# A change to a kernel

A Trainium2 kernel in raw Bass. Each change is traced through the code before it is run; then its result is given, and at the end why.

## The inputs

From the reference program:

~~~python
kernel_name = 'mk_xattn_seq_d2_seqx_r8_3dee25'
~~~

The reference program's inputs, by name, type and shape:

~~~text
x: float32 [2, 512, 128]
ctx_1024: float32 [2, 77, 128]
L0_xattn_ln1_g: float32 [128]
L0_xattn_ln1_b: float32 [128]
L0_xattn_ln2_g: float32 [128]
L0_xattn_ln2_b: float32 [128]
L0_xattn_ln3_g: float32 [128]
L0_xattn_ln3_b: float32 [128]
L0_xattn_a1_wq: float32 [128, 128]
L0_xattn_a1_wk: float32 [128, 128]
L0_xattn_a1_wv: float32 [128, 128]
L0_xattn_a1_wo: float32 [128, 128]
L0_xattn_a1_bo: float32 [128]
L0_xattn_a2_wq: float32 [128, 128]
L0_xattn_a2_wk: float32 [128, 128]
L0_xattn_a2_wv: float32 [128, 128]
L0_xattn_a2_wo: float32 [128, 128]
L0_xattn_a2_bo: float32 [128]
L0_xattn_ff_w1: float32 [128, 1024]
L0_xattn_ff_b1: float32 [1024]
L0_xattn_ff_w2: float32 [512, 128]
L0_xattn_ff_b2: float32 [128]
L0_xattn_d_q1: float32 [1]
L0_xattn_d_k1: float32 [1]
L0_xattn_d_v1: float32 [1]
L0_xattn_d_w1: float32 [1]
L0_xattn_d_q2: float32 [1]
L0_xattn_d_k2: float32 [1]
L0_xattn_d_v2: float32 [1]
L0_xattn_d_w2: float32 [1]
L1_xattn_W_qkv: float32 [128, 384]
L1_xattn_W_self_out: float32 [128, 128]
L1_xattn_W_q: float32 [128, 128]
L1_xattn_W_kv: float32 [128, 256]
L1_xattn_W_cross_out: float32 [128, 128]
L1_xattn_W1: float32 [128, 512]
L1_xattn_b1: float32 [512]
L1_xattn_W2: float32 [512, 128]
L1_xattn_b2: float32 [128]
L1_xattn_ln1_scale: float32 [128]
L1_xattn_ln1_bias: float32 [128]
L1_xattn_ln2_scale: float32 [128]
L1_xattn_ln2_bias: float32 [128]
L1_xattn_ln3_scale: float32 [128]
L1_xattn_ln3_bias: float32 [128]
~~~

## The kernel

This version passes the check below. Parts that the changes do not touch are left out, as marked.

~~~python
import struct
from contextlib import ExitStack
import concourse.bass as bass
from concourse import mybir
F32 = mybir.dt.float32
BF16 = mybir.dt.bfloat16
FP16 = mybir.dt.float16
ALU = mybir.AluOpType
ACT = mybir.ActivationFunctionType
AX = mybir.AxisListType
P = 128
B, N, M = 2, 512, 77
H, DH = 16, 8
NB = N // P
F1 = 1024
F2 = 512
NC = F2 // P
VE = DH + 1
SCALE = float(DH) ** -0.5
EPS0, EPS1 = 1e-5, 1e-6
RND = 1.5 * 2.0 ** 23
H16 = 1024.0
BIG = 1.0e30
PARTS = 3
NSH = PARTS
USED = NSH + PARTS * PARTS * DH
ROWS = 96
ONES2 = struct.unpack("<f", struct.pack("<HH", 0x3F80, 0x3F80))[0]
HW = 5 * N // 2
KOFF = [0, N, 2 * N, N + 384]
GH = 4
LN_NAMES = ["L0_xattn_ln1_g", "L0_xattn_ln1_b", "L0_xattn_ln2_g", "L0_xattn_ln2_b", "L0_xattn_ln3_g", "L0_xattn_ln3_b",
            "L1_xattn_ln1_scale", "L1_xattn_ln1_bias", "L1_xattn_ln2_scale", "L1_xattn_ln2_bias",
            "L1_xattn_ln3_scale", "L1_xattn_ln3_bias"]
VROWS = len(LN_NAMES) + F1 // P + F2 // P
COL_B1_0 = len(LN_NAMES)
COL_B1_1 = COL_B1_0 + F1 // P
SCALARS = ["L0_xattn_d_q1", "L0_xattn_d_k1", "L0_xattn_d_v1", "L0_xattn_d_w1",
           "L0_xattn_d_q2", "L0_xattn_d_k2", "L0_xattn_d_v2", "L0_xattn_d_w2"]
SQUARE = ["L0_xattn_a1_wq", "L0_xattn_a1_wk", "L0_xattn_a1_wv", "L0_xattn_a1_wo",
          "L0_xattn_a2_wq", "L0_xattn_a2_wk", "L0_xattn_a2_wv", "L0_xattn_a2_wo",
          "L1_xattn_W_self_out", "L1_xattn_W_q", "L1_xattn_W_cross_out"]
BIASES = ["L0_xattn_a1_bo", "L0_xattn_a2_bo", "L0_xattn_ff_b2", "L1_xattn_b2"]
def build(nc, ins, out, stop=99):
    ctx = ExitStack()
    with ctx:
        def sb(name, shape, dt=F32):
            return ctx.enter_context(nc.sbuf_tensor(name, shape, dt))
        def sem(name):
            return ctx.enter_context(nc.semaphore(name))
# ... lines 51 to 60 left out
        identb = sb("identb", [P, P], BF16)
        mask_qk = sb("mask_qk", [P, P], BF16)
# ... lines 63 to 88 left out
        q_st = sb("q_st", [ROWS, B * H * N], BF16)
        k_st = sb("k_st", [P, B * H * N], BF16)
# ... lines 91 to 127 left out
        pt1 = arena[:].rearrange("p (r g n) -> p r g n", r=2, g=GH)
# ... lines 129 to 131 left out
        ps = ctx.enter_context(nc.psum_tensor("ps", [P, 8, N], F32))
        scr_q = nc.dram_tensor("scr_q", [B, PARTS, PARTS, P, N], BF16, kind="Internal").ap()
        scr_k = nc.dram_tensor("scr_k", [B, PARTS, P, N], BF16, kind="Internal").ap()
        scr_m = nc.dram_tensor("scr_m", [B, PARTS * H, N], BF16, kind="Internal").ap()
# ... lines 136 to 158 left out
        f_mm, f_act, f_mul, f_out, g_mm, g_act, g_out = (sem("f_" + n) for n in
            ["mm", "act", "mul", "out", "mm1", "act1", "out1"])
        s_hi, s_r, s_mid, s_lo, s_v, s_rows, y_q, s_w = (sem("s_" + n) for n in
            ["hi", "r", "mid", "lo", "v", "rows", "yq", "w"])
        s_scr, k_scr = ([sem(n + str(b)) for b in range(B)] for n in ["s_scr", "k_scr"])
        s_stk = {n + str(b): sem("s_stk_" + n + str(b)) for n in "qk" for b in range(B)}
        m_scores, m_max, m_chain, m_parts, m_T, m_Ts, m_scr, m_row = (sem("m_" + n) for n in
            ["scores", "max", "chain", "parts", "T", "Ts", "scr", "row"])
        p_scores, p_exp, p_pv, p_ox, p_T, p_rec, p_norm = (sem("p_" + n) for n in
            ["scores", "exp", "pv", "ox", "T", "rec", "norm"])
        stored = sem("stored")
        block = ctx.enter_context(nc.Block())
        def tok(b):
            return slice(NB * b, NB * b + NB)
        def feat(b):
            return slice(N * b, N * b + N)
        def bank16(k):
            return ps[:, k, :].bitcast(FP16)
        @block.sync
        def _(sp):
# ... lines 179 to 192 left out
            sp.dma_start(ffw2[:], ins["L0_xattn_ff_w2"].rearrange("(c p) n -> p c n", p=P)).then_inc(ld["ff"], 16)
            for b in range(B if stop > 2 else 0):
                sp.wait_ge(s_lo, 2 * b + 1)
                for t in range(PARTS):
# ... lines 197 to 199 left out
                sp.wait_ge(s_rows, 1)
                sp.dma_start(q_st[NSH:USED, b * H * N:(b + 1) * H * N],
                             scr_q[b].rearrange("t r (d h) n -> (t r d) (h n)", d=DH)).then_inc(s_stk["q%d" % b], 16)
            for b in range(B if stop > 2 else 0):
                sp.wait_ge(m_Ts, b + 1)
                sp.dma_start(scr_m[b], nmT[:]).then_inc(m_scr, 16)
                sp.wait_ge(m_scr, 16 * (b + 1))
                sp.dma_start(q_st[0:PARTS, b * H * N:(b + 1) * H * N].rearrange("t (h n) -> t h n", h=H),
                             scr_m[b].rearrange("(t h) n -> t h n", t=PARTS)).then_inc(m_row, 16)
            sp.wait_ge(res_ready, B * 6 if stop > 5 else B * (stop + 1))
            sp.dma_start(out.rearrange("b (n p) d -> p (b n) d", p=P), x[:]).then_inc(stored, 16)
            sp.wait_ge(stored, 16)
        @block.gpsimd
        def _(pool):
            pool.memset(ident[:], 0.0).then_inc(consts_pool, 1)
            pool.memset(neghalf[:], -0.5).then_inc(consts_pool, 1)
            pool.memset(ones_row[:], 1.0).then_inc(consts_pool, 1)
            pool.memset(mask_qk[:], 0.0).then_inc(consts_pool, 1)
            pool.memset(mask_kq[:], 0.0).then_inc(consts_pool, 1)
            pool.memset(headmask[:], 1.0).then_inc(consts_pool, 1)
# ... lines 220 to 222 left out
            pool.affine_select(out=ident[:], in_=ident[:], compare_op=ALU.not_equal, fill=1.0, base=0,
                               pattern=[[-1, P]], channel_multiplier=1).then_inc(consts_pool, 1)
            pool.affine_select(out=mask_qk[:], in_=mask_qk[:], compare_op=ALU.is_ge, fill=-BIG, base=0,
                               pattern=[[-1, P]], channel_multiplier=1).then_inc(consts_pool, 1)
            pool.affine_select(out=mask_kq[:], in_=mask_kq[:], compare_op=ALU.is_ge, fill=-BIG, base=0,
# ... lines 228 to 233 left out
            pool.tensor_copy(ident16[:], ident[:]).then_inc(consts_pool, 1)
            pool.tensor_copy(identb[:], ident[:]).then_inc(consts_pool, 1)
            def rstd_of(g):
                b = g % B
                pool.wait_ge(ln_var, g + 1)
                pool.tensor_tensor(rstd[:, tok(b)], vareps[:, tok(b)], neghalf[:], ALU.pow).then_inc(ln_rstd, 1)
            def quantise(i, r, j):
                u = 2 * i + j
                pool.wait_ge(a_rec, u + 1)
                if not (isinstance(i, int) and i < 1):
                    pool.wait_ge(a_quant, u - 1)
                pool.nop(nofuse=True)
                pool.tensor_scalar(prec[:, j, :], rsum[:, j, :], rscal[:, 3:4], None, ALU.mult).then_inc(a_scaled, 1)
                pool.wait_ge(a_scaled, u + 1)
                if not (isinstance(i, int) and i < 2):
                    pool.wait_ge(a_T, u - 3)
                pool.nop(nofuse=True)
                for q in range(2):
                    w = pool.tensor_scalar(p16[:, r, j, q, :], pexp[:, j, q, :], prec[:, j, q:q + 1], H16,
# ... lines 253 to 255 left out
            rstd_of(1)
            pool.memset(q_st[:].bitcast(F32), 0.0).then_inc(s_rows, 1)
            for i in range(2):
                for j in range(2):
# ... lines 260 to 268 left out
            def normalise(v, r):
                pool.wait_ge(x_chain, 3 * v + 3)
                if not (isinstance(v, int) and v == 0):
                    pool.wait_ge(x_16, v)
                pool.nop(nofuse=True)
                pool.tensor_tensor(xn, xpr[r], xrec[:, r, :].unsqueeze(2).to_broadcast([P, H, M]), ALU.mult)\
                    .then_inc(x_norm, 1)
# ... lines 276 to 286 left out
            pool.tensor_copy(wqk.rearrange("p (w d h) -> p w d h", w=2, d=DH),
                             wqkv[:, 0:2 * P].rearrange("p (w h d) -> p w d h", w=2, d=DH)).then_inc(s_w, 1)
            pool.memset(k_st[0:NSH, :].bitcast(F32), ONES2).then_inc(s_rows, 1)
            if stop < 3:
                return
# ... lines 292 to 302 left out
        def _(act):
# ... lines 304 to 316 left out
            def norm_out(g):
                s, b = g // B, g % B
                act.wait_ge(ln_T, g + 1)
                if g == 0:
                    act.wait_ge(consts_dve, 5)
                nc.scalar.activation(nT[:, feat(b)], ps[:, 4 * b, :], ACT.Identity,
                                     bias=cols[:, 2 * s + 1:2 * s + 2], scale=cols[:, 2 * s:2 * s + 1])\
                    .then_inc(ln_out, 1)
            def out_T(g):
                b = g % B
                act.wait_ge(o_T, g + 1)
                nc.scalar.activation(oT[:, feat(b)], ps[:, 4 * b, :], ACT.Copy).then_inc(o_Ts, 1)
# ... lines 329 to 332 left out
            def exps(i, j):
                u = 2 * i + j
                act.wait_ge(a_bias, u + 1)
                if not (isinstance(i, int) and i == 0):
                    act.wait_ge(a_quant, u - 1)
                for q in range(2):
                    nc.scalar.activation(pexp[:, j, q, :], ps[:, 2 * j + q, :], ACT.Exp,
                                         bias=nbias[:, j, q:q + 1], scale=lgs[:, 0:1],
                                         accum_out=psums[:, j, q:q + 1]).then_inc(a_exp, 1)
            def mask_k1(i):
                nc.scalar.activation(k_st[:, bass.ds((H + i) * N, N)], ki[:, feat(1)], ACT.Copy,
                                     scale=headmask[:, bass.ds(i, 1)]).then_inc(a_mask1, 1)
            for j in range(2):
                exps(0, j)
# ... lines 347 to 361 left out
            def cross_exp(v, r):
                act.wait_ge(x_sub, v + 1)
                if not (isinstance(v, int) and v < 2):
                    act.wait_ge(x_norm, v - 1)
                nc.scalar.activation(xpr[r], xs, ACT.Exp, scale=lgs[:, 1:2]).then_inc(x_exp, 1)
            def cross_16(v):
                act.wait_ge(x_norm, v + 1)
                if not (isinstance(v, int) and v == 0):
                    act.wait_ge(x_T, v)
                nc.scalar.activation(x16[:], xn, ACT.Copy, bias=H16).then_inc(x_16, 1)
# ... lines 372 to 376 left out
                cross_16(2 * k - 1)
                cross_exp(2 * k + 1, 1)
                cross_16(2 * k)
            cross_16(B * NB - 1)
            out_T(2)
            out_T(3)
            if stop < 2:
                return
            norm_out(4)
            norm_out(5)
            for b in range(B):
                for c in range(NC):
                    n = NC * b + c
                    act.wait_ge(f_mm, n + 1)
                    if n >= 2:
                        act.wait_ge(f_mul, n - 1)
                    nc.scalar.activation(gact[:, c % 2, :], ps[:, 4 * b + 2 * (c % 2), :], ACT.Gelu,
                                         bias=cols[:, COL_B1_0 + NC + c:COL_B1_0 + NC + c + 1]).then_inc(f_act, 1)
            if stop < 3:
                return
            norm_out(6)
            norm_out(7)
            for b in range(B):
                for w, dst in enumerate([qp[b], kp[b]]):
                    n = 2 * b + w
                    act.wait_ge(proj_done, 8 + 3 * b + w + 1)
                    nc.scalar.activation(dst[:, 0, :], ps[:, 4 * b + 1 + w, :], ACT.Copy).then_inc(s_hi, 1)
                    act.wait_ge(s_r, n + 1)
                    nc.scalar.activation(dst[:, 1, :], res[:, w, :], ACT.Copy).then_inc(s_mid, 1)
            act.wait_ge(a_pv, 2 * B * H)
            for b in range(B):
                act.wait_ge(s_lo, 2 * b + 2)
                act.dma_start(scr_k[b].rearrange("r p n -> p r n"), kp[b]).then_inc(k_scr[b], 16)
            for b in range(B):
                act.wait_ge(k_scr[b], 16)
                for t in range(PARTS):
                    at = NSH + PARTS * t * DH
                    act.dma_start(k_st[at:at + PARTS * DH, b * H * N:(b + 1) * H * N],
                                  scr_k[b].rearrange("r (d h) n -> (r d) (h n)", d=DH)).then_inc(s_stk["k%d" % b], 16)
            def shift_rows(b):
                act.wait_ge(m_T, b + 1)
                if b == 1:
                    act.wait_ge(m_scr, 16)
                nc.scalar.activation(nmT[:], ps[0:PARTS * H, 0, :].bitcast(BF16)[:, 0:N], ACT.Copy).then_inc(m_Ts, 1)
            def exp_T(i, g, group, r):
                act.wait_ge(p_scores, 2 * i + 1)
                if g == 0 and not (isinstance(group, int) and group < 2):
                    act.wait_ge(p_pv, group - 1)
                nc.scalar.activation(pt1[:, r, g, 0:2 * N], ps[:, 2:4, :], ACT.Exp, scale=SCALE).then_inc(p_exp, 1)
                act.wait_ge(p_scores, 2 * i + 2)
                nc.scalar.activation(pt1[:, r, g, 2 * N:HW], ps[:, 4, 0:N // 2], ACT.Exp, scale=SCALE)\
                    .then_inc(p_exp, 1)
            def copy_out(group, r):
                act.wait_ge(p_pv, group + 1)
                if not (isinstance(group, int) and group == 0):
                    act.wait_ge(p_T, group)
                nc.scalar.activation(ox[:], ps[:, 5 + r, :], ACT.Copy).then_inc(p_ox, 1)
            def exp_group(group, r):
                for g in range(GH):
                    exp_T(GH * group + g, g, group, r)
                    if g == 1 and not (isinstance(group, int) and group == 0):
                        copy_out(group - 1, 1 - r)
            shift_rows(0)
            exp_group(0, 0)
            exp_group(1, 1)
            exp_group(2, 0)
            exp_group(3, 1)
            shift_rows(1)
            with act.Fori(B, 2 * B) as k:
                exp_group(2 * k, 0)
                exp_group(2 * k + 1, 1)
            copy_out(2 * GH - 1, 1)
            out_T(4)
            out_T(5)
            if stop < 4:
                return
            norm_out(8)
            norm_out(9)
            for b in range(B):
                act.wait_ge(proj_done, 14 + b + 1)
                nc.scalar.activation(gact[:, b, :], ps[:, 4 * b + 1, :], ACT.Copy).then_inc(y_q, 1)
            def cross1_exp(v, r):
                act.wait_ge(y_sub, v + 1)
                if not (isinstance(v, int) and v < 2):
                    act.wait_ge(y_T, 4 * v - 4)
                nc.scalar.activation(xpr[r], xs, ACT.Exp, scale=SCALE).then_inc(y_exp, 1)
            def cross1_copy(v):
                if not (isinstance(v, int) and v == 0):
                    act.wait_ge(y_pv, v)
                for k in range(4):
                    act.wait_ge(y_T, 4 * v + k + 1)
                    nc.scalar.activation(xpT1[:, GH * k * P:GH * (k + 1) * P], ps[0:M, 4 + k % 2, :], ACT.Copy)\
                        .then_inc(y_evac, 1)
            def cross1_ox(v):
                act.wait_ge(y_pv, v + 1)
                if not (isinstance(v, int) and v == 0):
                    act.wait_ge(y_oT, v)
                nc.scalar.activation(ox[:], ps[:, 6, :], ACT.Copy).then_inc(y_ox, 1)
# ... lines 475 to 503 left out
        def _(pe):
            mm = nc.tensor.matmul
            pe.wait_ge(consts_pool, 15)
            pe.wait_ge(ld["rows"], 16 * (len(LN_NAMES) + 2))
            pe.wait_ge(ld["scal"], 16 * 8)
            pe.wait_ge(ld["ctx"], 16)
            pe.transpose(ps[:, 6, 0:VROWS], vrows[:], ident[0:VROWS, 0:VROWS])
            mm(ps[:, 6, 64:72], ones_row[:], scal_row[:], start=True, stop=True).then_inc(cols_ps, 1)
            for b in range(B):
                t = pe.transpose(ps[:, 7, M * b:M * b + M], ctx_tok[:, b, :], ident[0:M, 0:M])
            t.then_inc(ctx_T, 1)
            def norm_T(g):
                b = g % B
                pe.wait_ge(ln_xhat, g + 1)
                for n in range(NB):
                    t = pe.transpose(ps[:, 4 * b, n * P:(n + 1) * P], xhat[:, NB * b + n, :], ident[:])
                t.then_inc(ln_T, 1)
            def project(b, bank, w):
                return mm(ps[:, bank, :], w, nT[:, feat(b)], start=True, stop=True)
            def project_tok(b, bank, w):
                for n in range(NB):
                    t = mm(ps[:, bank, n * P:(n + 1) * P], nT[:, N * b + n * P:N * b + (n + 1) * P], w,
                           start=True, stop=True)
                return t
            def out_T(g):
                b = g % B
                if g < 4:
                    pe.wait_ge(o_tok, g + 1)
                elif g < 6:
                    pe.wait_ge(p_norm, GH * (b + 1))
                else:
                    pe.wait_ge(y_norm, NB * (b + 1))
                for n in range(NB):
                    t = pe.transpose(ps[:, 4 * b, n * P:(n + 1) * P], otok[:, b, n * P:(n + 1) * P], ident[:])
                t.then_inc(o_T, 1)
            def out_proj(g, w):
                b = g % B
                pe.wait_ge(o_Ts, g + 1)
                for n in range(NB):
                    t = mm(ps[:, 4 * b + 1, n * P:(n + 1) * P], oT[:, N * b + n * P:N * b + (n + 1) * P], w,
                           start=True, stop=True)
                t.then_inc(o_wo, 1)
            norm_T(0)
# ... lines 547 to 556 left out
            def scores(u):
                i, j = u // 2, u % 2
                b = i // H
                if i < H:
                    pe.wait_ge(a_mask, i + 1)
                else:
                    pe.wait_ge(a_mask1, i - H + 1)
                for q in range(2):
                    if u >= 2:
                        pe.wait_ge(a_exp, 2 * u + q - 3)
                    at = b * N + (2 * j + q) * P
                    mm(ps[:, 2 * j + q, :], qi[:, at:at + P], k_st[:, i * N:(i + 1) * N],
                       start=True, stop=True).then_inc(a_scores, 1)
            def transposes(u):
                i, j = u // 2, u % 2
                pe.wait_ge(a_quant, u + 1)
                if u >= 2:
                    pe.wait_ge(a_evac, u - 1)
                for q in range(2):
                    for k in range(NB):
                        at = (q * NB + k) * P
                        t = pe.transpose(bank16(4 + j)[:, at:at + P], p16[:, i % 2, j, q, k * P:(k + 1) * P],
                                         ident16[:])
                t.then_inc(a_T, 1)
            def pv(u):
                i, j = u // 2, u % 2
                b, h = i // H, i % H
                pe.wait_ge(a_evac, u + 1)
                for q in range(2):
                    for k in range(NB):
                        at = (2 * j + q) * P + h * DH
                        w = (NB * b + k) * P + h * DH
                        t = mm(ps[:, 6 + b, at:at + DH], pT[:, j, q, k, :], vi[:, w:w + DH],
                               start=(k == 0), stop=(k == NB - 1))
                t.then_inc(a_pv, 1)
            pe.wait_ge(quantised, 6)
            if stop > 0:
                pe.wait_ge(ld["w_a2"], 48)
                pe.wait_ge(ld["l1a"], 16 * 5)
                mm(ps[:, 7, 0:B * M], wsq[SQUARE[5]][:], ctxT[:], start=True, stop=True)
                for b in range(B):
                    mm(ps[0:M, 7, 256 + b * P:256 + (b + 1) * P], ctxT[:, b * M:(b + 1) * M], wsq[SQUARE[6]][:],
                       start=True, stop=True)
                mm(ps[:, 6, 0:B * M], wkv[:, 0:P], ctxT[:], start=True, stop=True)
                for b in range(B):
                    t = mm(ps[0:M, 6, 256 + b * P:256 + (b + 1) * P], ctxT[:, b * M:(b + 1) * M], wkv[:, P:2 * P],
                           start=True, stop=True)
                t.then_inc(c_ready, 1)
            UNITS = 2 * B * H
            for u in range(UNITS + 4):
                if u < UNITS:
                    scores(u)
                if 3 <= u < UNITS + 3:
                    transposes(u - 3)
                if u == 4 and stop > 0:
                    pe.wait_ge(c_kv, 4)
                if u >= 4:
# ... lines 614 to 627 left out
            def cross_scores(v):
                if v:
                    pe.wait_ge(x_sub, v)
                for k in range(4):
                    t = mm(ps[:, k, 0:HM4], qi[:, v * P:(v + 1) * P],
                           k2bd[:, v // NB, 4 * k:4 * k + 4, :], start=True, stop=True)
                t.then_inc(x_scores, 1)
            def cross_T(v):
                pe.wait_ge(x_16, v + 1)
                if v:
                    pe.wait_ge(x_evac, v)
                for h in range(H):
                    t = pe.transpose(bank16(4 + h // 8)[0:M, (h % 8) * P:(h % 8 + 1) * P], x16[:, h, :], ident16[:])
                t.then_inc(x_T, 1)
            def cross_pv(v):
                pe.wait_ge(x_evac, v + 1)
                for h in range(H):
                    at = (v % NB) * P + h * DH
                    t = mm(ps[:, 6 + v // NB, at:at + DH], xpT[:, h * P:(h + 1) * P],
                           v2i[:, v // NB, h * DH:(h + 1) * DH], start=True, stop=True)
                t.then_inc(x_pv, 1)
            pe.wait_ge(c_bd, 2)
            pe.wait_ge(quantised, 8)
            for v in range(B * NB + 3):
                if v < B * NB:
                    cross_scores(v)
                if v >= 3:
                    cross_pv(v - 3)
                if 2 <= v < B * NB + 2:
                    cross_T(v - 2)
            out_T(2)
            out_T(3)
            out_proj(2, wsq[SQUARE[7]][:])
            out_proj(3, wsq[SQUARE[7]][:])
            if stop < 2:
                return
            norm_T(4)
            norm_T(5)
            pe.wait_ge(ld["ff"], 32)
            for b in range(B):
                pe.wait_ge(ln_out, 4 + b + 1)
                for c in range(NC):
                    n = NC * b + c
                    if c >= 2:
                        pe.wait_ge(f_mul, n - 1)
                    mm(ps[:, 4 * b + 2 * (c % 2), :], ffw1[:, F2 + c * P:F2 + (c + 1) * P], nT[:, feat(b)],
                       start=True, stop=True)
                    mm(ps[:, 4 * b + 2 * (c % 2) + 1, :], ffw1[:, c * P:(c + 1) * P], nT[:, feat(b)],
                       start=True, stop=True).then_inc(f_mm, 1)
            def second_product(b, w):
                for n in range(NB):
                    for c in range(NC):
                        t = mm(ps[:, 4 * b, n * P:(n + 1) * P], gg[:, c, N * b + n * P:N * b + (n + 1) * P], w[:, c, :],
                               start=(c == 0), stop=(c == NC - 1))
                return t
            for b in range(B):
                pe.wait_ge(f_mul, NC * (b + 1))
                second_product(b, ffw2).then_inc(f_out, 1)
            if stop < 3:
                return
            norm_T(6)
            norm_T(7)
            pe.wait_ge(s_w, 1)
            for b in range(B):
                pe.wait_ge(ln_out, 6 + b + 1)
                for w in range(2):
                    project(b, 4 * b + 1 + w, wqk[:, w * P:(w + 1) * P]).then_inc(proj_done, 1)
                project_tok(b, 4 * b + 3, wqkv[:, 2 * P:3 * P]).then_inc(proj_done, 1)
            def max_scores(i):
                for q in range(NB):
                    n = (q + 1) * P
                    if NB * i + q >= 2:
                        pe.wait_ge(m_max, NB * i + q - 1)
                    mm(ps[:, q % 2, 0:n], q_st[:, i * N + q * P:i * N + n], k_st[0:ROWS, i * N:i * N + n],
                       start=True, stop=False)
                    mm(ps[:, q % 2, q * P:n], identb[:], mask_qk[:], start=False, stop=True).then_inc(m_scores, 1)
            def shift_T(b):
                pe.wait_ge(m_parts, b + 1)
                for q in range(NB):
                    t = pe.transpose(ps[0:PARTS * H, 0, :].bitcast(BF16)[:, q * P:(q + 1) * P],
                                     nmp[:, q].rearrange("p t h -> p (t h)"), identb[:])
                t.then_inc(m_T, 1)
            def scores_T(i):
                for k in (0, 1, 3, 2):
                    n = N - k * P
                    if i:
                        pe.wait_ge(p_exp, 2 * i - (0 if k == 2 else 1))
                    bank, at = 2 + KOFF[k] // N, KOFF[k] % N
                    mm(ps[:, bank, at:at + n], k_st[0:ROWS, i * N + k * P:i * N + (k + 1) * P],
                       q_st[:, i * N + k * P:(i + 1) * N], start=True, stop=False)
                    t = mm(ps[:, bank, at:at + P], identb[:], mask_kq[:], start=False, stop=True)
                    if k >= 2:
                        t.then_inc(p_scores, 1)
            def pv1(group):
                b, r = group // GH, group % 2
                pe.wait_ge(p_exp, 2 * GH * (group + 1))
                if group >= 2:
                    pe.wait_ge(p_ox, group - 1)
                for k in range(NB):
                    for g in range(GH):
                        w = (NB * b + k) * H * VE + ((group % GH) * GH + g) * VE
                        t = mm(ps[32 * g:32 * g + 32, 5 + r, k * P:N], v1[:, w:w + 32],
                               pt1[:, r, g, KOFF[k]:KOFF[k] + N - k * P],
                               start=(k == 0), stop=(k == NB - 1), skip_group_check=True)
                t.then_inc(p_pv, 1)
            def out_T1(group):
                pe.wait_ge(p_ox, group + 1)
                if group:
                    pe.wait_ge(p_norm, group)
                for q in range(NB):
                    t = pe.transpose(ps[:, 7, q * P:(q + 1) * P], ox[:, q * P:(q + 1) * P], ident[:])
                t.then_inc(p_T, 1)
            pe.wait_ge(s_v, 2)
            pe.wait_ge(s_lo, 4)
            pe.wait_ge(s_rows, 2)
            pe.wait_ge(s_stk["q0"], 16)
            pe.wait_ge(s_stk["k0"], 16 * PARTS)
            for i in range(H):
                max_scores(i)
            shift_T(0)
            pe.wait_ge(s_stk["q1"], 16)
            pe.wait_ge(s_stk["k1"], 16 * PARTS)
            pe.wait_ge(m_Ts, 1)
            for i in range(B * H):
                if i < H:
                    max_scores(i + H)
                if i == 0:
                    pe.wait_ge(m_row, 16)
                if i == H:
                    shift_T(1)
                    pe.wait_ge(m_row, 32)
                scores_T(i)
                if i % GH == 0 and i:
                    pv1(i // GH - 1)
                if i % GH == 2 and i > GH:
                    out_T1(i // GH - 1)
            pv1(B * GH - 1)
            out_T1(B * GH - 1)
            out_T(4)
            out_T(5)
            out_proj(4, wsq[SQUARE[8]][:])
            out_proj(5, wsq[SQUARE[8]][:])
            if stop < 4:
                return
            norm_T(8)
            norm_T(9)
            for b in range(B):
                pe.wait_ge(ln_out, 8 + b + 1)
                project(b, 4 * b + 1, wsq[SQUARE[9]][:]).then_inc(proj_done, 1)
            def cross1_scores(v):
                if v:
                    pe.wait_ge(y_sub, v)
                for k in range(4):
                    t = mm(ps[:, k, 0:HM4], gact[:, v // NB, (v % NB) * P:(v % NB + 1) * P],
                           k1bd[:, v // NB, 4 * k:4 * k + 4, :], start=True, stop=True)
                t.then_inc(y_scores, 1)
            def cross1_T(v):
                pe.wait_ge(y_exp, v + 1)
                for k in range(4):
                    if v or k >= 2:
                        pe.wait_ge(y_evac, 4 * v + k - 1)
                    for g in range(GH):
                        t = pe.transpose(ps[0:M, 4 + k % 2, g * P:(g + 1) * P], xpr[v % 2][:, GH * k + g, :], ident[:])
                    t.then_inc(y_T, 1)
            def cross1_pv(v):
                pe.wait_ge(y_evac, 4 * v + 4)
                if v:
                    pe.wait_ge(y_ox, v)
                for k in range(4):
                    for g in range(GH):
                        h = 4 * k + g
                        w = ((v // NB) * H + h) * VE
                        t = mm(ps[32 * g:32 * g + 32, 6, k * P:(k + 1) * P], v1x[:, w:w + 32],
                               xpT1[:, h * P:(h + 1) * P], start=True, stop=True,
                               skip_group_check=True)
                t.then_inc(y_pv, 1)
            def cross1_oT(v):
                pe.wait_ge(y_ox, v + 1)
                if v:
                    pe.wait_ge(y_norm, v)
                for k in range(4):
                    t = pe.transpose(ps[:, 7, k * P:(k + 1) * P], ox[:, k * P:(k + 1) * P], ident[:])
                t.then_inc(y_oT, 1)
# ... lines 811 to 830 left out
            for b in range(B):
                pe.wait_ge(ln_out, 10 + b + 1)
                for c in range(NC):
                    mm(ps[:, 4 * b + c, :], w1[:, c * P:(c + 1) * P], nT[:, feat(b)], start=True, stop=True)\
                        .then_inc(g_mm, 1)
            for b in range(B):
# ... lines 837 to 839 left out
        def _(dve):
# ... lines 841 to 843 left out
            def constants():
                dve.wait_ge(cols_ps, 1)
                nc.vector.tensor_copy(cols[:], ps[:, 6, 0:VROWS]).then_inc(consts_dve, 1)
                nc.vector.tensor_copy(scal[:], ps[:, 6, 64:72]).then_inc(consts_dve, 1)
                dve.wait_ge(consts_dve, 2)
                nc.vector.reciprocal(rscal[:], scal[:]).then_inc(consts_dve, 1)
                nc.vector.scalar_tensor_tensor(out=lgs[:], in0=sv[:, 0, :], scalar=SCALE, in1=sv[:, 1, :],
                                               op0=ALU.mult, op1=ALU.mult).then_inc(consts_dve, 1)
                tt(ods[:], sv[:, 2, :], sv[:, 3, :], ALU.mult).then_inc(consts_dve, 1)
                dve.wait_ge(consts_dve, 5)
            def norm_stats(g, eps):
                b = g % B
                if g < B:
                    dve.wait_ge(ld["x%d" % b], 16)
                else:
                    dve.wait_ge(res_ready, g - B + 1)
                for n in range(NB):
# ... lines 861 to 868 left out
            def norm_apply(g):
                b = g % B
                dve.wait_ge(ln_rstd, g + 1)
                for n in range(NB):
                    k = NB * b + n
                    t = ts(xhat[:, k, :], x[:, k, :], mv[:, k, 0:1], rstd[:, k:k + 1], ALU.subtract, ALU.mult)
                t.then_inc(ln_xhat, 1)
            def quantise(src, dst, r, rows, n):
                ts(qt[0:rows, 0:n], src, r, RND, ALU.mult, ALU.add).then_inc(qchain, 1)
                link_count[0] += 1
                dve.wait_ge(qchain, link_count[0])
                ts(qt2[0:rows, 0:n], qt[0:rows, 0:n], RND - 128.0, RND + 127.0, ALU.max, ALU.min).then_inc(qchain, 1)
                link_count[0] += 1
                dve.wait_ge(qchain, link_count[0])
                return ts(dst, qt2[0:rows, 0:n], RND, None, ALU.subtract)
            def residual(b, bank_view):
                return tt(x[:, tok(b), :], bank_view, x[:, tok(b), :], ALU.add).then_inc(res_ready, 1)
            def add_bias(b, name, norms, count):
                dve.wait_ge(ln_xhat, norms)
                bc = bias_bc[name][:].unsqueeze(1).to_broadcast([P, NB, P])
                tt(x[:, tok(b), :], x[:, tok(b), :], bc, ALU.add).then_inc(c_dve, 1)
                dve.wait_ge(c_dve, count)
# ... lines 891 to 900 left out
            for h in range(H):
                ts(k_st[:, h * N:(h + 1) * N], ki[:, feat(0)], headmask[:, h:h + 1], None, ALU.mult)\
                    .then_inc(a_mask, 1)
            if stop > 0:
# ... lines 905 to 919 left out
            def row_max(i, j):
                dve.wait_ge(a_scores, 4 * i + 2 * j + 2)
                nc.vector.tensor_reduce(nmax[:, j, :], ps[:, 2 * j:2 * j + 2, :], AX.X, ALU.max, negate=True)\
                    .then_inc(a_max, 1)
            def row_bias(i, j):
                dve.wait_ge(a_max, 2 * i + j + 1)
                if not (isinstance(i, int) and i == 0):
                    dve.wait_ge(a_exp, 4 * i + 2 * j - 2)
                ts(nbias[:, j, :], nmax[:, j, :], lgs[:, 0:1], None, ALU.mult).then_inc(a_bias, 1)
            def row_rec(i, j):
                dve.wait_ge(a_exp, 4 * i + 2 * j + 2)
                if not (isinstance(i, int) and i == 0):
                    dve.wait_ge(a_scaled, 2 * i + j - 1)
                nc.vector.reciprocal(rsum[:, j, :], psums[:, j, :]).then_inc(a_rec, 1)
            def evacuate(i, j):
                dve.wait_ge(a_T, 2 * i + j + 1)
                if not (isinstance(i, int) and i == 0):
                    dve.wait_ge(a_pv, 2 * i + j - 1)
                ts(pT[:, j], bank16(4 + j), H16, 255.0, ALU.subtract, ALU.min).then_inc(a_evac, 1)
            def step(i, full=True):
                row_max(i, 0)
                row_rec(i - 1, 1)
                row_bias(i, 0)
                if full:
                    evacuate(i - 2, 1)
                row_max(i, 1)
                row_rec(i, 0)
                row_bias(i, 1)
                evacuate(i - 1, 0)
# ... lines 949 to 952 left out
            row_bias(0, 1)
            step(1, False)
            step(2)
            with dve.Fori(3, B * H) as i:
# ... lines 957 to 979 left out
            def heads4(t):
                return t.rearrange("p (k h) m -> p k h m", k=4)
            def bc(t):
                return t[:].rearrange("p (k h) -> p k h", k=4).unsqueeze(3).to_broadcast([P, 4, 4, M])
            def shifted(v, scores_sem, max_sem, exp_sem, sub_sem):
                dve.wait_ge(scores_sem, v + 1)
                nc.vector.tensor_reduce(xmax[:].rearrange("p (k h) -> p k h", k=4), s_view, AX.X, ALU.max)\
                    .then_inc(max_sem, 1)
                dve.wait_ge(max_sem, v + 1)
                if not (isinstance(v, int) and v == 0):
                    dve.wait_ge(exp_sem, v)
                tt(heads4(xs), s_view, bc(xmax), ALU.subtract).then_inc(sub_sem, 1)
            def cross_rec(v, r):
                dve.wait_ge(x_exp, v + 1)
                nc.vector.tensor_reduce(xsum[:], xpr[r], AX.X, ALU.add).then_inc(x_chain, 1)
                dve.wait_ge(x_chain, 3 * v + 1)
                ts(xtmp[:], xsum[:], scal[:, 7:8], None, ALU.mult).then_inc(x_chain, 1)
                dve.wait_ge(x_chain, 3 * v + 2)
                if not (isinstance(v, int) and v < 2):
                    dve.wait_ge(x_norm, v - 1)
                nc.vector.reciprocal(xrec[:, r, :], xtmp[:]).then_inc(x_chain, 1)
            def cross_evac(v):
                dve.wait_ge(x_T, v + 1)
                if not (isinstance(v, int) and v == 0):
                    dve.wait_ge(x_pv, v)
                ts(xpT.rearrange("m (k n) -> m k n", k=2), ps[0:M, 4:6, :].bitcast(FP16), H16, 255.0,
                   ALU.subtract, ALU.min).then_inc(x_evac, 1)
            def cross_step(v, r, full=True):
                shifted(v, x_scores, x_max, x_exp, x_sub)
                cross_rec(v - 1, 1 - r)
                if full:
                    cross_evac(v - 2)
            shifted(0, x_scores, x_max, x_exp, x_sub)
            cross_step(1, 1, False)
            cross_step(2, 0)
            cross_step(3, 1)
# ... lines 1016 to 1022 left out
            for b in range(B):
                ts(otok[:, b, :], ps[:, 6 + b, :], ods[:, 1:2], None, ALU.mult).then_inc(o_tok, 1)
            for b in range(B):
                dve.wait_ge(o_wo, 2 + b + 1)
                residual(b, ps[:, 4 * b + 1, :])
            if stop < 2:
                return
            norm_stats(4, EPS0)
            norm_stats(5, EPS0)
            norm_apply(4)
            norm_apply(5)
            add_bias(0, BIASES[2], 5, 5)
            add_bias(1, BIASES[2], 6, 6)
            for b in range(B):
                for c in range(NC):
                    dve.wait_ge(f_act, NC * b + c + 1)
                    nc.vector.scalar_tensor_tensor(out=gg[:, c, feat(b)], in0=ps[:, 4 * b + 2 * (c % 2) + 1, :],
                                                   scalar=cols[:, COL_B1_0 + c:COL_B1_0 + c + 1],
                                                   in1=gact[:, c % 2, :], op0=ALU.add, op1=ALU.mult)\
                        .then_inc(f_mul, 1)
            for b in range(B):
                dve.wait_ge(f_out, b + 1)
                residual(b, ps[:, 4 * b, :])
            if stop < 3:
                return
            norm_stats(6, EPS1)
            norm_stats(7, EPS1)
            norm_apply(6)
            norm_apply(7)
            for b in range(B):
                for w, dst in enumerate([qp[b], kp[b]]):
                    n = 2 * b + w
                    dve.wait_ge(s_hi, n + 1)
                    tt(res[:, w, :], ps[:, 4 * b + 1 + w, :], dst[:, 0, :], ALU.subtract).then_inc(s_r, 1)
                    dve.wait_ge(s_mid, n + 1)
                    tt(dst[:, 2, :], res[:, w, :], dst[:, 1, :], ALU.subtract).then_inc(s_lo, 1)
                dve.wait_ge(proj_done, 8 + 3 * b + 3)
                nc.vector.tensor_copy(v1[:, NB * H * VE * b:NB * H * VE * (b + 1)]
                                      .rearrange("p (r e) -> p r e", e=VE)[:, :, 0:DH],
                                      ps[:, 4 * b + 3, :].rearrange("p (r e) -> p r e", e=DH)).then_inc(s_v, 1)
            nmflat = nm[:].rearrange("p b n -> p (b n)")
            def max1(i, b):
                for q in range(NB):
                    dve.wait_ge(m_scores, NB * i + q + 1)
                    nc.vector.tensor_reduce(nmflat[:, bass.ds(i + (NB - 1) * H * b + H * q, 1)],
                                            ps[:, q % 2, 0:(q + 1) * P], AX.X, ALU.max, negate=True).then_inc(m_max, 1)
            def shift_parts(b):
                src = nm[:, b].rearrange("p (q h) -> p q h", q=NB)
                r = nm_r[:, b].rearrange("p (q h) -> p q h", q=NB)
                dve.wait_ge(m_max, NB * H * (b + 1))
                if b == 1:
                    dve.wait_ge(m_T, 1)
                nc.vector.tensor_copy(nmp[:, :, 0, :], src).then_inc(m_chain, 1)
                dve.wait_ge(m_chain, 3 * b + 1)
                tt(r, src, nmp[:, :, 0, :], ALU.subtract).then_inc(m_chain, 1)
                dve.wait_ge(m_chain, 3 * b + 2)
                nc.vector.tensor_copy(nmp[:, :, 1, :], r).then_inc(m_chain, 1)
                dve.wait_ge(m_chain, 3 * b + 3)
                tt(nmp[:, :, 2, :], r, nmp[:, :, 1, :], ALU.subtract).then_inc(m_parts, 1)
            o4 = ps[:, 7, :].rearrange("p (q g e) -> p q g e", q=4, e=32)
            grec4 = grec[:].rearrange("p (q g) -> p q g", q=4)
            def group_out(group, b):
                dve.wait_ge(p_T, group + 1)
                nc.vector.reciprocal(grec4, o4[:, :, :, DH]).then_inc(p_rec, 1)
                dve.wait_ge(p_rec, group + 1)
                dst = otok[:, b, :].rearrange("p (q r) -> p q r", q=NB)
                at = (group - b * GH) * GH * DH
                tt(dst[:, :, bass.ds(at, GH * DH)].rearrange("p q (g e) -> p q g e", e=DH), o4[:, :, :, 0:DH],
                   grec4.unsqueeze(3).to_broadcast([P, NB, GH, DH]), ALU.mult).then_inc(p_norm, 1)
            with dve.Fori(0, H) as i:
                max1(i, 0)
            shift_parts(0)
            with dve.Fori(H, H + GH) as i:
                max1(i, 1)
            with dve.Fori(1, GH) as k:
                for g in range(GH):
                    max1(GH * k + g + H, 1)
                group_out(k - 1, 0)
            shift_parts(1)
            group_out(GH - 1, 0)
            with dve.Fori(GH, B * GH) as k:
                group_out(k, 1)
            for b in range(B):
                dve.wait_ge(o_wo, 4 + b + 1)
                residual(b, ps[:, 4 * b + 1, :])
            if stop < 4:
                return
            norm_stats(8, EPS1)
            norm_stats(9, EPS1)
            norm_apply(8)
            norm_apply(9)
            oflat = otok[:].rearrange("p b n -> p (b n)")
            def cross1_out(v):
                dve.wait_ge(y_oT, v + 1)
                nc.vector.reciprocal(grec4, o4[:, :, :, DH]).then_inc(y_rec, 1)
                dve.wait_ge(y_rec, v + 1)
                tt(oflat[:, bass.ds(v * P, P)].rearrange("p (k g e) -> p k g e", k=4, e=DH), o4[:, :, :, 0:DH],
                   grec4.unsqueeze(3).to_broadcast([P, 4, GH, DH]), ALU.mult).then_inc(y_norm, 1)
            def cross1_step(v):
                shifted(v, y_scores, y_max, y_exp, y_sub)
                if not (isinstance(v, int) and v < 4):
                    cross1_out(v - 4)
            shifted(0, y_scores, y_max, y_exp, y_sub)
# ... lines 1126 to 1145 left out
_INS = ["x", "ctx_1024"] + LN_NAMES + SCALARS + SQUARE + BIASES + [
    "L0_xattn_ff_w1", "L0_xattn_ff_b1", "L0_xattn_ff_w2", "L1_xattn_W_qkv", "L1_xattn_W_kv",
    "L1_xattn_W1", "L1_xattn_b1", "L1_xattn_W2"]
STOP = 5
def kernel(**inputs):
    import numpy as _np
    import concourse.bacc as _bacc
    from concourse.bass_utils import run_bass_kernel_spmd as _run
    nc = _bacc.Bacc("TRN2", target_bir_lowering=False, num_devices=1)
    arrays, args = {}, {}
    for name in _INS:
        a = _np.ascontiguousarray(inputs[name])
        arrays[f"in_{name}"] = a
        args[name] = nc.dram_tensor(f"in_{name}", a.shape, mybir.dt.from_np(a.dtype), kind="ExternalInput").ap()
    out = nc.dram_tensor("out_x", (B, N, P), F32, kind="ExternalOutput").ap()
# ... lines 1161 to 1164 left out
~~~

## The check

Each version is built for the chip and then run in the instruction-level simulator with its race detector on. The run must end, and the outputs must be finite and agree with the reference within bounds. A version can fail by a data race, a semaphore race, a deadlock, NaN or inf, wrong values, a read of memory that it has not written, or a refusal by the build. The simulator fills memory that was never written with NaN and refuses most reads of bytes that still belong to an earlier tile.

## Change 1, to the kernel above

~~~diff
--- before.py
+++ after.py
@@ -419,11 +419,13 @@
                     act.wait_ge(m_scr, 16)
                 nc.scalar.activation(nmT[:], ps[0:PARTS * H, 0, :].bitcast(BF16)[:, 0:N], ACT.Copy).then_inc(m_Ts, 1)
             def exp_T(i, g, group, r):
-                act.wait_ge(p_scores, 2 * i + 1)
                 if g == 0 and not (isinstance(group, int) and group < 2):
                     act.wait_ge(p_pv, group - 1)
-                nc.scalar.activation(pt1[:, r, g, 0:2 * N], ps[:, 2:4, :], ACT.Exp, scale=SCALE).then_inc(p_exp, 1)
-                act.wait_ge(p_scores, 2 * i + 2)
+                act.wait_ge(p_scores, 3 * i + 1)
+                nc.scalar.activation(pt1[:, r, g, 0:N], ps[:, 2, :], ACT.Exp, scale=SCALE).then_inc(p_exp, 1)
+                act.wait_ge(p_scores, 3 * i + 2)
+                nc.scalar.activation(pt1[:, r, g, N:2 * N], ps[:, 3, :], ACT.Exp, scale=SCALE).then_inc(p_exp, 1)
+                act.wait_ge(p_scores, 3 * i + 3)
                 nc.scalar.activation(pt1[:, r, g, 2 * N:HW], ps[:, 4, 0:N // 2], ACT.Exp, scale=SCALE)\
                     .then_inc(p_exp, 1)
             def copy_out(group, r):
@@ -693,34 +695,35 @@
                 for w in range(2):
                     project(b, 4 * b + 1 + w, wqk[:, w * P:(w + 1) * P]).then_inc(proj_done, 1)
                 project_tok(b, 4 * b + 3, wqkv[:, 2 * P:3 * P]).then_inc(proj_done, 1)
-            def max_scores(i):
-                for q in range(NB):
+            def max_scores(i, blocks):
+                for q in blocks:
                     n = (q + 1) * P
-                    if NB * i + q >= 2:
-                        pe.wait_ge(m_max, NB * i + q - 1)
-                    mm(ps[:, q % 2, 0:n], q_st[:, i * N + q * P:i * N + n], k_st[0:ROWS, i * N:i * N + n],
+                    bank, ring = (q, NB) if i < H else (q % 2, 2)
+                    if NB * i + q >= ring:
+                        pe.wait_ge(m_max, NB * i + q + 1 - ring)
+                    mm(ps[:, bank, 0:n], q_st[:, i * N + q * P:i * N + n], k_st[0:ROWS, i * N:i * N + n],
                        start=True, stop=False)
-                    mm(ps[:, q % 2, q * P:n], identb[:], mask_qk[:], start=False, stop=True).then_inc(m_scores, 1)
+                    mm(ps[:, bank, q * P:n], identb[:], mask_qk[:], start=False, stop=True).then_inc(m_scores, 1)
             def shift_T(b):
                 pe.wait_ge(m_parts, b + 1)
                 for q in range(NB):
                     t = pe.transpose(ps[0:PARTS * H, 0, :].bitcast(BF16)[:, q * P:(q + 1) * P],
                                      nmp[:, q].rearrange("p t h -> p (t h)"), identb[:])
                 t.then_inc(m_T, 1)
-            def scores_T(i):
-                for k in (0, 1, 3, 2):
+            def scores_T(i, blocks):
+                for k in blocks:
                     n = N - k * P
-                    if i:
-                        pe.wait_ge(p_exp, 2 * i - (0 if k == 2 else 1))
-                    bank, at = 2 + KOFF[k] // N, KOFF[k] % N
+                    if k < 3 and i:
+                        pe.wait_ge(p_exp, 3 * i - 2 + k)
+                    bank, at = [(2, 0), (3, 0), (4, 0), (3, N - P)][k]
                     mm(ps[:, bank, at:at + n], k_st[0:ROWS, i * N + k * P:i * N + (k + 1) * P],
                        q_st[:, i * N + k * P:(i + 1) * N], start=True, stop=False)
                     t = mm(ps[:, bank, at:at + P], identb[:], mask_kq[:], start=False, stop=True)
-                    if k >= 2:
+                    if k != 1:
                         t.then_inc(p_scores, 1)
             def pv1(group):
                 b, r = group // GH, group % 2
-                pe.wait_ge(p_exp, 2 * GH * (group + 1))
+                pe.wait_ge(p_exp, 3 * GH * (group + 1))
                 if group >= 2:
                     pe.wait_ge(p_ox, group - 1)
                 for k in range(NB):
@@ -743,20 +746,23 @@
             pe.wait_ge(s_stk["q0"], 16)
             pe.wait_ge(s_stk["k0"], 16 * PARTS)
             for i in range(H):
-                max_scores(i)
+                max_scores(i, range(NB))
             shift_T(0)
             pe.wait_ge(s_stk["q1"], 16)
             pe.wait_ge(s_stk["k1"], 16 * PARTS)
             pe.wait_ge(m_Ts, 1)
             for i in range(B * H):
                 if i < H:
-                    max_scores(i + H)
+                    max_scores(i + H, (0, 1))
                 if i == 0:
                     pe.wait_ge(m_row, 16)
                 if i == H:
                     shift_T(1)
                     pe.wait_ge(m_row, 32)
-                scores_T(i)
+                scores_T(i, (0, 1, 3))
+                if i < H:
+                    max_scores(i + H, (2, 3))
+                scores_T(i, (2,))
                 if i % GH == 0 and i:
                     pv1(i // GH - 1)
                 if i % GH == 2 and i > GH:
@@ -1065,7 +1071,8 @@
                 for q in range(NB):
                     dve.wait_ge(m_scores, NB * i + q + 1)
                     nc.vector.tensor_reduce(nmflat[:, bass.ds(i + (NB - 1) * H * b + H * q, 1)],
-                                            ps[:, q % 2, 0:(q + 1) * P], AX.X, ALU.max, negate=True).then_inc(m_max, 1)
+                                            ps[:, q if b == 0 else q % 2, 0:(q + 1) * P], AX.X, ALU.max, negate=True)\
+                        .then_inc(m_max, 1)
             def shift_parts(b):
                 src = nm[:, b].rearrange("p (q h) -> p q h", q=NB)
                 r = nm_r[:, b].rearrange("p (q h) -> p q h", q=NB)
~~~

### Trace

1. Hunks in order.
- `exp_T` on ACT: two exps per unit become three, over banks 2, 3 and 4. The `p_scores` waits become 3i+1, 3i+2 and 3i+3, `p_exp` rises by 3 per unit, and the `p_pv` wait moves to the front.
- `max_scores` on PE: takes a `blocks` list. Banks 0-3 with a ring of 4 for i < H, banks 0-1 with a ring of 2 after that. It touches `m_max` and `m_scores`.
- `scores_T` on PE: takes `blocks`, has new `p_exp` waits and a literal bank table, and increments `p_scores` for k != 1.
- `pv1`: waits for `3 * GH * (group + 1)`.
- PE driver loop: splits both helpers and interleaves them.
- DVE `max1`: reads bank q for b == 0 and q % 2 otherwise.

2. Bank table against what `pv1` reads. KOFF is [0, 512, 1024, 896], so the old expression gave (2,0), (3,0), (4,0), (3,384). The new list is [(2,0), (3,0), (4,0), (3,384)], which is identical. ACT writes `pt1[..., 0:N]` from bank 2, `N:2*N` from bank 3 and `2*N:HW` (256 columns) from bank 4 columns 0:256. k=1 supplies 384 columns and k=3 supplies 128, so bank 3 is fully written. `pv1` finds each block at `KOFF[k]` as before. The new ACT operands are two-dimensional fp32 PSUM reads with SBUF outputs, which that engine may do.

3. `p_scores` counts. Blocks are issued 0, 1, 3, then 2, with increments at k = 0, 3, 2. For i=0: bank 2 complete at 1, bank 3 at 2, bank 4 at 3. For i=17: 52, 53, 54, against ACT's 3i+1, 3i+2, 3i+3 = 52, 53, 54. For i=31: 94, 95, 96. Each increment sits on the mask matmul that closes its block. The TensorE page of the Trainium skill says matmuls start and complete in program order, so count 3i+2 also covers k=1, which has no increment of its own.

4. Reuse of banks 2-4 between units. k=0 waits `p_exp` 3i-2, k=1 waits 3i-1, k=2 waits 3i. Unit i-1 raises the count to 3(i-1)+1 = 3i-2 after its bank 2 read, 3i-1 after bank 3, and 3i after bank 4. At i=1 these are 1, 2, 3; at i=31 they are 91, 92, 93. k=3 has no wait of its own: it writes bank 3 behind k=1 on the same queue, and k=1's wait already freed that bank.

5. Does k=3's `start=True` in bank 3 damage k=1? The PSUM page of the Trainium skill says the first matmul of a group clears the written bits of the whole bank over its quadrants, but not the data. Both k=1 matmuls are already issued, so nothing further accumulates there. The inserted `max_scores` blocks (2, 3) sit between complete groups and use banks 0 and 1, so no open group is split.

6. `pv1` count. Group 0 needs units 0-3, which is 12 increments = 3*4*1. Group 7 needs 96, the final total. Slot reuse of `pt1` remains guarded by `p_pv` >= group-1 at g == 0, before the first write. Could moving that wait earlier block? For group 2 it needs `pv1(0)`, issued at PE i=4 after unit 4's scores, needing only `p_exp` 12; ACT has finished units 0-7 before it asks. In general `pv1(group-2)` is issued at PE i = 4(group-1), before unit 4*group.

7. First pass of `max_scores`, ring 4. i=0 has no waits. At i=1, q=0 the value is 4+0+1-4 = 1, which is DVE's read of (0,0), the previous user of bank 0. At i=15, q=3 the value is 60, the read of (14,3). DVE waits `m_scores` NB*i+q+1 and reads bank q with b=0, so the banks match.

8. Banks 2 and 3 are new to this pass: who held them? Projections for b=0 put k in bank 2 and v in bank 3. Bank 2 is read by ACT (`s_hi`) and DVE (`s_r`). PE waits `s_lo` 4, and each `s_lo` follows DVE waits on `s_hi` and `s_mid`, with ACT's `s_mid` behind the `s_r` wait. Bank 3 is read by the `v1` copy, which increments `s_v`; PE waits `s_v` 2. Both holders are therefore finished.

9. Handover from the first pass to `scores_T(0)`, which has no `p_exp` wait and writes banks 2 and 3. DVE's last reads there are (15,2) and (15,3). `shift_T(0)` waits `m_parts` 1, and `shift_parts(0)` begins after `m_max` >= 64. PE passed that wait earlier, so all 64 reads are done. Bank 0 holds the transposed shifts until ACT copies them; `m_Ts` 1 precedes `max_scores(16, (0, 1))`.

10. Second pass, ring 2. i=16: q=0 waits 63 and q=1 waits 64, both already met. q=2 waits 65, the read of (16,0) from bank 0; q=3 waits 66. At i=17, q=0 waits 67, the read of (16,2). DVE with b=1 reads q % 2. The last block (31,3) waits 126, the read of (31,1).

11. Cycles caused by splitting the loop? DVE performs `group_out(0, 0)` after reductions through unit 23, then unit 24. PE issues unit 23's blocks at i=7 and `out_T1(0)` at i=6. That transpose needs `p_ox` 1, from ACT after unit 5's exps, which need `pv1(0)` at i=4. PE at i=8 wants a reduction of unit 24 for q=2, reachable because `p_T` 1 is already given. At i=5, k=0 waits `p_exp` 13, ACT's first exp of unit 4; ACT is not behind `copy_out(0)` yet. At i=6 the waits are 16, 17, 18, from unit 5, again before `copy_out(0)`.

12. End of the second pass: DVE's `group_out(2, 0)` needs `p_T` 3, issued at i=14, then `shift_parts(1)` needs `m_max` 128, whose blocks are all issued by i=15. `shift_T(1)` at i=16 then proceeds. ACT reaches `shift_rows(1)` after unit 15's exps, and sync's `m_row` 32 follows. No ring closes on itself.

13. `q_st` rows 0:3: `m_row` 16 still precedes `scores_T(0)`. The batch 1 rows are written by sync only after `m_Ts` 2, behind `shift_T(1)` and so behind every batch 1 max matmul, blocks (2, 3) included. `arena` aliases lie partly in left-out lines; printed `pt1` writes still come only after a `p_scores` increment, which is behind the same PE waits on the stack DMAs.

14. No fault was met. The riskiest new access is `scores_T(0)` writing banks 2 and 3 straight after DVE's first-pass maxima; `pe.wait_ge(m_parts, b + 1)` behind `dve.wait_ge(m_max, NB * H * (b + 1))` closes it. All counts rescale consistently from 2 to 3. The forecast is a pass, with the small remainder resting on unseen users of `p_exp` or `p_scores`.

Verdict before the run: it passes the check (chance of passing: 95 in 100).

### Result

The version passed the check.

## Why change 1 passed

A near version failed with a data race:

~~~text
PsumBankConflict: PSUM bank conflict (core 0): PE WRITE(ps) and the earlier Activation READ(ps) both use PSUM bank 4, partitions 0-31, and nothing orders them: the earlier instruction is Activation instruction #223 and engine PE is only synchronized with Activation instructions through #222.
Prior Instruction I-502 : ACT Activation wait:S[p_scores]>=3 out=[dt.float32@arena_set+1024:[[10240, 128], [1, 256]]] in=[dt.float32@ps_set+2048:[[4096, 128], [1, 256]], 0, 0.3535533905932738, 0] func=ActivationFunctionType.Exp  update:S[p_exp]++1
[cut]
~~~

From that version to this one:

~~~diff
--- before.py
+++ after.py
@@ -422,5 +422,4 @@
                 if g == 0 and not (isinstance(group, int) and group < 2):
                     act.wait_ge(p_pv, group - 1)
-                half = (g % 2) * (N // 2)
                 act.wait_ge(p_scores, 3 * i + 1)
                 nc.scalar.activation(pt1[:, r, g, 0:N], ps[:, 2, :], ACT.Exp, scale=SCALE).then_inc(p_exp, 1)
@@ -428,5 +427,5 @@
                 nc.scalar.activation(pt1[:, r, g, N:2 * N], ps[:, 3, :], ACT.Exp, scale=SCALE).then_inc(p_exp, 1)
                 act.wait_ge(p_scores, 3 * i + 3)
-                nc.scalar.activation(pt1[:, r, g, 2 * N:HW], ps[:, 4, half:half + N // 2], ACT.Exp, scale=SCALE)\
+                nc.scalar.activation(pt1[:, r, g, 2 * N:HW], ps[:, 4, 0:N // 2], ACT.Exp, scale=SCALE)\
                     .then_inc(p_exp, 1)
             def copy_out(group, r):
@@ -715,9 +714,7 @@
                 for k in blocks:
                     n = N - k * P
-                    if k in (0, 1) and i:
+                    if k < 3 and i:
                         pe.wait_ge(p_exp, 3 * i - 2 + k)
-                    if k == 2 and i >= 2:
-                        pe.wait_ge(p_exp, 3 * i - 3)
-                    bank, at = [(2, 0), (3, 0), (4, (i % 2) * (N // 2)), (3, N - P)][k]
+                    bank, at = [(2, 0), (3, 0), (4, 0), (3, N - P)][k]
                     mm(ps[:, bank, at:at + n], k_st[0:ROWS, i * N + k * P:i * N + (k + 1) * P],
                        q_st[:, i * N + k * P:(i + 1) * N], start=True, stop=False)
~~~

The easiest place to break was the reuse of bank 4. Unit i's k=2 block overwrites what ACT's third exp of unit i-1 reads. In the passing version `if k < 3 and i: pe.wait_ge(p_exp, 3 * i - 2 + k)` makes k=2 wait for 3i. At i=1 that is 3, the increment of unit 0's bank 4 read.

The near version alternated 256-column halves of bank 4 and let k=2 wait only `3 * i - 3`, and only for i >= 2. At i=1, PE's last exp wait was k=1's, `p_exp` 2. Unit 0's third exp, instruction #223 (I-502, `p_scores`>=3, reading bank 4), had no ordering with PE's next write there. The message says PE was synchronized only through #222, which fits. Unit 1's write is the likely pair, since the message does not print it. Its columns start at 256 and ACT's read covers 0 to 255, so no bytes overlap.

The rule comes from the message and the Trainium skill's PSUM page: two engines on one bank and quadrant must be ordered even at different columns.

Banks 0-3 in the first pass hold because DVE reads `q if b == 0 else q % 2`, matching PE's ring of 4. `pe.wait_ge(m_parts, b + 1)` closes the handover to `scores_T(0)`.

On a chip. No chip run of this version is shown, and a pass in the simulator leaves that open.

The trace in hindsight. The forecast was right. Step 4 decided it: the k=2 wait of 3i, recounted as 3 at i=1 and 93 at i=31, is what the near version lacked. Its counts, and those of steps 3, 6, 7 and 10, hold.

Step 11's "after unit 5's exps, which need pv1(0)" holds through PE's queue order and not through a semaphore wait of those exps: group 1's exps have no `p_pv` wait (`group < 2`), but `scores_T(5)`, which feeds them, is issued behind `pv1(0)`. `copy_out(0)` itself waits for `p_pv` 1. The no-cycle finding stands. Step 14 ranked the maxima handover as riskiest, while the near run points at bank 4. Step 13 left the `arena` aliases to unseen lines; the pass settles those and the unseen users of the semaphores for the simulator only.

To carry over. When a PSUM wait is split into per-bank counts, or a bank is halved between two engines, check for each write that the wait covers the last read anywhere in that bank and quadrant, not only of the same columns.
